# Two-layer deformable-attention transformer with sampled keys, learned position bias and MLP

A Trainium2 kernel in raw Bass, and a series of changes to it. Each change is traced through the code, then its result is given.

The kernel runs two layers over two images, which gives four segments of four head pairs, and walks them in 256 steps and a short tail on all engines at once. `plan()` assigns the stages of its slot tables to an engine and a step; stages of the next segment (convolution, offsets, bilinear sampling, keys and values) are threaded between the steps of the position-bias network of the current one. The PE writes three rotating double-bank PSUM pairs, whose turns are counted with `pair_filled` and `pair_emptied`, and two score banks, `scores[0]` and `scores[1]`. The scalar and vector engines empty the pairs, the sync engine moves features and reciprocals of the softmax sums through DRAM, and gpsimd clears buffers and widens the softmax maximum. Explicit semaphores order the engines, and `ordered` adds a wait between dependent instructions on one engine.

## The inputs

The reference program's inputs, by name, type and shape:

~~~text
x: float32 [2, 128, 32, 32]
L0_conv_bn1_g: float32 [128]
L0_conv_bn1_b: float32 [128]
L0_conv_bn2_g: float32 [128]
L0_conv_bn2_b: float32 [128]
L0_conv_qw: float32 [8, 16, 16]
L0_conv_kw: float32 [8, 16, 16]
L0_conv_vw: float32 [8, 16, 16]
L0_conv_out_w: float32 [128, 128]
L0_conv_out_b: float32 [128]
L0_conv_off_dw_w: float32 [16, 1, 6, 6]
L0_conv_off_dw_b: float32 [16]
L0_conv_off_pw_w: float32 [2, 16]
L0_conv_cpb_w1: float32 [2, 32]
L0_conv_cpb_b1: float32 [32]
L0_conv_cpb_w2: float32 [32, 32]
L0_conv_cpb_b2: float32 [32]
L0_conv_cpb_w3: float32 [32, 1]
L0_conv_cpb_b3: float32 [1]
L0_conv_mlp_w1: float32 [512, 128]
L0_conv_mlp_b1: float32 [512]
L0_conv_mlp_w2: float32 [128, 512]
L0_conv_mlp_b2: float32 [128]
L1_conv_bn1_g: float32 [128]
L1_conv_bn1_b: float32 [128]
L1_conv_bn2_g: float32 [128]
L1_conv_bn2_b: float32 [128]
L1_conv_qw: float32 [8, 16, 16]
L1_conv_kw: float32 [8, 16, 16]
L1_conv_vw: float32 [8, 16, 16]
L1_conv_out_w: float32 [128, 128]
L1_conv_out_b: float32 [128]
L1_conv_off_dw_w: float32 [16, 1, 6, 6]
L1_conv_off_dw_b: float32 [16]
L1_conv_off_pw_w: float32 [2, 16]
L1_conv_cpb_w1: float32 [2, 32]
L1_conv_cpb_b1: float32 [32]
L1_conv_cpb_w2: float32 [32, 32]
L1_conv_cpb_b2: float32 [32]
L1_conv_cpb_w3: float32 [32, 1]
L1_conv_cpb_b3: float32 [1]
L1_conv_mlp_w1: float32 [512, 128]
L1_conv_mlp_b1: float32 [512]
L1_conv_mlp_w2: float32 [128, 512]
L1_conv_mlp_b2: float32 [128]
~~~

## The kernel

This version passes the check below. Parts that the changes do not touch are left out, as marked.

~~~python
from contextlib import ExitStack
import numpy as np
import concourse.bass as bass
from concourse import mybir
F32 = mybir.dt.float32
F32R = mybir.dt.float32r
BF16 = mybir.dt.bfloat16
ALU = mybir.AluOpType
ACT = mybir.ActivationFunctionType
AX_X = mybir.AxisListType.X
LAYERS, B, C, H, W = 2, 2, 128, 32, 32
G, DH = 8, 16
HW = H * W
KS, DF = 6, 4
HD = WD = 8
NKV = HD * WD
HID = 32
FF = 4 * C
OFF_SCALE = 4.0
EPS = 1e-05
PAD = H + 2
SEGS = LAYERS * B
PAIRS = G // 2
UNITS = SEGS * PAIRS
ROWS = CT = 4
STRIDES = 8
PHASES = 2 * UNITS
UNIT_STEPS = 2 * STRIDES
SEG_STEPS = PAIRS * UNIT_STEPS
ALL_STEPS = SEGS * SEG_STEPS
HALF = HW // 2
CHUNKS = HW // 128
MLP_PARTS = FF // 128
UPS = MLP_PARTS // 2
H1_BUFS = 3
H2_BUFS = 2
RING = 3
PRODUCTS = ((0, 0), (0, 1), (0, 2), (1, 0), (1, 1), (2, 0))
FY_ROWS = len(PRODUCTS) * CT
BIAS_ROWS = (FY_ROWS, FY_ROWS + 1, FY_ROWS + 2)
VEC = ["bn1_g", "bn1_b", "bn2_g", "bn2_b", "out_b", "mlp_b2", "dw_b", "w1x", "w1y", "b1", "b3"]
# ... lines 42 to 47 left out
WCOLS = _at
MLP_AT = COLS["mlp_w1"][0]
EARLY = COLS["qw"][1]
CONST, _at = {}, 0
for _name, _n in [("ident", 128), ("gridq", W), ("gridkv", 2), ("neg_x", 1), ("neg_y", CHUNKS), ("ones", 32), ("own", 2),
                  ("part", 3), ("is_bias", 1), ("own_key", 128)]:
    CONST[_name] = (_at, _at + _n)
    _at += _n
CCOLS = _at
BEFORE_SLOTS = {
    ("dve", "norm1", 0): 28, ("pe", "q", 0): 28, ("act", "q_out", 0): 28, ("dve", "conv_products", 0): 31,
    ("dve", "conv_products", 1): 32,
    ("pe", "image_t", 0): 30, ("act", "image_t_out", 0): 30, ("dve", "conv_sum", 0): 33,
    ("dve", "conv_sum", 1): 34, ("act", "conv_gelu", 0): 33, ("pe", "offset", 0): 35,
    ("act", "offset_tanh", 0): 35, ("dve", "positions", 0): 38, ("pe", "spread", 0): 37,
    ("act", "features", 0): 37, ("act", "spread_out", 0): 37, ("dve", "features_sign", 0): 40,
    ("act", "distances", 0): 39, ("act", "distances", 1): 40, ("act", "distances", 2): 41,
    ("act", "distances", 3): 42, ("dve", "hats", 0): 43, ("dve", "hats", 1): 45,
    ("dve", "hat_products", 0): 46, ("dve", "hat_products", 1): 47, ("pe", "sample", 0): 48, ("dve", "sample_out", 0): 50,
    ("pe", "keys_values", 0): 51, ("act", "keys_values_out", 0): 51,
}
AFTER_SLOTS = {
    ("pe", "attend", 0): 5, ("act", "attend_out", 0): 5, ("dve", "reciprocal", 0): 9, ("dve", "divide", 0): 12,
    ("pe", "project", 0): 12, ("dve", "residual1", 0): 14, ("pe", "mlp_up", 0): 14, ("act", "mlp_gelu", 0): 14,
    ("pe", "mlp_up", 1): 15, ("act", "mlp_gelu", 1): 15, ("pe", "mlp_down", 0): 17, ("dve", "residual2", 0): 19,
}
SOFTMAX_SLOTS = {("pe", "scores_t"): 2, ("dve", "score_max"): 4, ("pool", "widen_max"): 3,
                 ("pe", "max_off"): 4, ("act", "exp"): 4}
TERMS_SLOT = 12
PROLOGUE = {
    "pe": ["q", "image_t", "offset", "spread", "u_rows"],
    "act": ["q_out", "image_t_out", "conv_gelu", "offset_tanh", "features", "spread_out"] + ["distances"] * 4,
    "dve": ["norm1", "w1y_rows", "conv_products", "conv_products", "conv_sum", "conv_sum", "positions", "features_sign",
            "fy_weights", "hats", "hats", "hidden_terms"],
}
LATE_SLOTS = {("dve", "hat_products", 0): 2, ("dve", "hat_products", 1): 2,
              ("pe", "sample", 0): 3, ("dve", "sample_out", 0): 4, ("pe", "keys_values", 0): 5,
              ("act", "keys_values_out", 0): 5}
LAST = 2 * SEGS - 1
PART = HALF // 2
TAIL_SLOTS = {
    ("dve", "invert_last", 0): 8, ("pe", "project_last", 0): 8, ("dve", "invert_last", 1): 9, ("pe", "project_last", 1): 10,
    ("dve", "residual1_last", 0): 10, ("pe", "up_last", 0): 11, ("act", "gelu_last", 0): 11,
    ("dve", "residual1_last", 1): 12, ("pe", "up_last", 1): 12, ("act", "gelu_last", 1): 12,
    ("pe", "down_last", 0): 13, ("dve", "residual2_last", 0): 13, ("pe", "down_last", 1): 14,
    ("dve", "residual2_last", 1): 14,
}
QK_STRIDE = 6
def plan():
    at = {e: {} for e in ("pe", "act", "dve", "pool")}
    parts = {}
    for (engine, stage, part) in list(BEFORE_SLOTS) + list(AFTER_SLOTS):
        parts[engine, stage] = max(parts.get((engine, stage), 0), part + 1)
    def put(engine, step, stage, n):
        at[engine].setdefault(step, []).append((stage, n))
    for engine, stages in PROLOGUE.items():
        for k, stage in enumerate(stages):
            put(engine, -1, stage, stages[:k].count(stage))
    for (engine, stage, n), step in LATE_SLOTS.items():
        put(engine, step, stage, n)
    put("pe", 20, "u_rows", 1)
    put("dve", 21, "fy_weights", 1)
    for half in range(2 * SEGS):
        end = SEG_STEPS * (half // 2 + 1) - STRIDES * (1 - half % 2)
        for (engine, stage, part), step in AFTER_SLOTS.items():
            if half < LAST or stage == "attend":
                put(engine, end + step, stage, parts[engine, stage] * half + part)
    for (engine, stage, part), step in TAIL_SLOTS.items():
        put(engine, ALL_STEPS + step, stage, part)
    for phase in range(PHASES):
        for (engine, stage), step in SOFTMAX_SLOTS.items():
            put(engine, STRIDES * (phase + 1) + step, stage, phase)
    for unit in range(1, UNITS):
        put("dve", UNIT_STEPS * (unit - 1) + TERMS_SLOT, "hidden_terms", unit)
    for seg in range(1, SEGS):
        for (engine, stage, part), step in BEFORE_SLOTS.items():
            put(engine, SEG_STEPS * (seg - 1) + step, stage, parts[engine, stage] * seg + part)
    return at
PLAN = plan()
LAST_STEP = max(max(at) for at in PLAN.values())
RELEASES = {"up_last": MLP_PARTS, "spread": 2, "keys_values": 5, "attend": 2, "mlp_up": 2}
RING_STAGES = ("u_rows", "q", "image_t", "offset", "spread", "sample", "keys_values", "scores_t", "attend",
# ... lines 130 to 133 left out
    def fill(stage, n):
        pair = free.pop(0)
        before = emptied[pair]
        filled[pair] += 1
        emptied[pair] += RELEASES.get(stage, 1)
        place[stage, n] = (pair, filled[pair], before, emptied[pair])
        return pair
# ... lines 141 to 153 left out
PLACE = ring()
def build(nc, x_in, consts, weights, x_out, features_dram, fy_dram, reciprocals_dram):
    with ExitStack() as ctx:
        def sb(name, shape, dt=F32):
            return ctx.enter_context(nc.sbuf_tensor(name, shape, dt))
        def ps(name, n):
            return ctx.enter_context(nc.psum_tensor(name, [128, n], F32))
        def sem(name):
            return ctx.enter_context(nc.semaphore(name))
# ... lines 163 to 206 left out
        pairs = [ps(f"pair{k}", HW) for k in range(RING)]
        scores = [ps(f"scores{k}", HALF) for k in range(2)]
        const_loaded = sem("const_loaded")
        x_loaded = [sem(f"x_loaded{b}") for b in range(B)]
        early_loaded = [sem(f"early_loaded{l}") for l in range(LAYERS)]
        late_loaded = [sem(f"late_loaded{l}") for l in range(LAYERS)]
        setup_done = sem("setup_done")
        borders_zeroed = sem("borders_zeroed")
        ones_set = sem("ones_set")
        ones_stored = sem("ones_stored")
        xn_ready = sem("xn_ready")
        conv_multiplied = [sem(f"conv_multiplied{k}") for k in range(2)]
        conv_ready = sem("conv_ready")
        gelu_ready = sem("gelu_ready")
        pos_ready = sem("pos_ready")
        coord_ready = sem("coord_ready")
        first_abs_ready = sem("first_abs_ready")
        logs_ready = sem("logs_ready")
        feat_ready = sem("feat_ready")
        feat_stored = sem("feat_stored")
        fy_ready = sem("fy_ready")
        fy_stored = sem("fy_stored")
        hats_ready = sem("hats_ready")
# ... lines 230 to 233 left out
        fy_loaded = sem("fy_loaded")
        terms_ready = sem("terms_ready")
        w1y_ready = sem("w1y_ready")
        u_ready = sem("u_ready")
# ... lines 238 to 264 left out
        def w(l, name):
            a, b = COLS[name]
            return wts[l][:, a:b]
        def cst(name):
            a, b = CONST[name]
            return const[:, a:b]
        def bank(h):
            return slice(HALF * h, HALF * (h + 1))
        def last(part):
            return slice(HALF + PART * part, HALF + PART * (part + 1))
        def part_of(part):
            return slice(PART * part, PART * (part + 1))
        def pair_of(stage, n):
            return pairs[PLACE[stage, n][0]]
        def wait_filled(engine, stage, n):
            pair, filled, _, _ = PLACE[stage, n]
            engine.wait_ge(pair_filled[pair], filled)
        def wait_emptied(engine, stage, n):
            pair, _, _, emptied = PLACE[stage, n]
            engine.wait_ge(pair_emptied[pair], emptied)
        def conv_product(engine, seg, oy):
            q = qpad[seg % 2][:]
            taps = w(seg // B, "dw_w").rearrange("p (a k) -> p a k", a=1).broadcast_to([128, WD, KS * KS])\
                .rearrange("p o (a b) -> p o a b", a=KS)
            window = bass.AP(tensor=q.tensor, offset=q.offset + DF * oy * PAD,
                             ap=[q.ap[0], [DF, WD], [PAD, KS], [1, KS]])
            out = conv_prod[:, WD * oy:WD * (oy + 1)].rearrange("p o (a b) -> p o a b", a=KS)
            return engine.tensor_tensor(out, window, taps, ALU.mult)
        block = ctx.enter_context(nc.Block())
        @block.sync
        def _(sp):
# ... lines 296 to 309 left out
            def store_features(seg):
                sp.wait_ge(feat_ready, seg + 1)
                sp.dma_start(features_dram[seg].rearrange("c u k q -> k (c u) q"), feat[:]).then_inc(feat_stored, 16)
            def store_fy(seg, parts):
                for k, (part, _) in enumerate(PRODUCTS):
                    if part in parts:
                        sp.wait_ge(fy_ready, 3 * seg + part + 1)
                        sp.dma_start(fy_dram[seg, k], fy_part[part][:].rearrange("p u q -> p (u q)")).then_inc(fy_stored, 16)
            def load_features(unit):
                seg, pair, p = unit // PAIRS, unit % PAIRS, unit % 2
                sp.wait_ge(feat_stored, 16 * (seg + 1))
                if unit == 1:
                    sp.wait_ge(terms_ready, 2)
                if unit >= 2:
                    sp.wait_ge(h1_ready, UNIT_STEPS * (unit - 1))
# ... lines 325 to 342 left out
            def store_out(half):
                b, h = half // 2 % B, half % 2
                wait_emptied(sp, "mlp_down", half)
                sp.dma_start(x_out[b][:, bank(h)], x[b][:, bank(h)]).then_inc(out_stored, 16)
# ... lines 347 to 373 left out
            for part in range(2):
                sp.wait_ge(last_out_ready, part + 1)
                sp.dma_start(x_out[B - 1][:, last(part)], x[B - 1][:, last(part)]).then_inc(out_stored, 16)
            sp.wait_ge(out_stored, 16 * (2 * B + 1))
        @block.gpsimd
        def _(pool):
            def widen_max(phase):
                wait_emptied(pool, "scores_t", phase)
                if phase:
                    pool.wait_ge(max_taken_off, phase)
                pool.tensor_copy(neg_max_wide[:], neg_max[phase % 2][:].unsqueeze(2).broadcast_to([128, CHUNKS, NKV]))\
                    .then_inc(max_widened, 1)
            stages = {"widen_max": widen_max}
            for p in range(2):
                pool.memset(qpad[p][:], 0.0).then_inc(borders_zeroed, 1)
            pool.memset(fy[0][:], 1.0).then_inc(ones_set, 1)
            for g in range(LAST_STEP + 1):
                for name, n in PLAN["pool"].get(g, []):
                    stages[name](n)
        @block.scalar
        def _(act):
            def relu2(g, j):
                wait_filled(act, "z", 2 * g + j)
                if g >= H2_BUFS:
                    act.wait_ge(bias_added, g - H2_BUFS + 1 + j)
                emptied("z", 2 * g + j, act.activation(h2[j][g % H2_BUFS][:].rearrange("p r n -> p (r n)"),
                                                       pair_of("z", 2 * g + j)[:], ACT.Relu))
            def copy_scores(phase):
# ... lines 402 to 405 left out
                if seg:
                    wait_filled(act, "attend", 2 * (seg - 1) + h)
                act.activation(probs[:, unit % PAIRS, bank(h)], scores[phase % 2][:], ACT.Identity, bias=w(seg // B, "b3"))\
                    .then_inc(scores_copied, 1)
            def ordered(ins):
                ordered.n += 1
                ins.then_inc(act_order, 1)
                act.wait_ge(act_order, ordered.n)
            ordered.n = 0
            def emptied(stage, n, ins):
                ins.then_inc(pair_emptied[PLACE[stage, n][0]], 1)
            def q_out(seg):
                if seg < 2:
                    act.wait_ge(borders_zeroed, 2)
                wait_filled(act, "q", seg)
                inner = qpad[seg % 2][:, 1:H + 1, 1:W + 1]
                emptied("q", seg, act.activation(inner, pair_of("q", seg)[:].rearrange("p (y x) -> p y x", y=H), ACT.Copy))
            def image_t_out(seg):
                wait_filled(act, "image_t", seg)
                emptied("image_t", seg, act.activation(image_t[:].rearrange("p k c -> p (k c)"), pair_of("image_t", seg)[:],
                                                       ACT.Copy))
            def conv_gelu(seg):
                act.wait_ge(conv_ready, 2 * (seg + 1))
                act.activation(conv_act[:], conv[:], ACT.Gelu, bias=w(seg // B, "dw_b")).then_inc(gelu_ready, 1)
            def offset_tanh(seg):
                wait_filled(act, "offset", seg)
                emptied("offset", seg, act.activation(tanh[:].rearrange("p c u -> p (c u)"),
                                                      pair_of("offset", seg)[:, 0:2 * PAIRS], ACT.Tanh))
            def features(seg):
                if seg:
                    act.wait_ge(pos_ready, seg + 1)
                    ordered(act.activation(pos_abs[:], pos[:], ACT.Abs))
                    act.wait_ge(feat_stored, 16 * seg)
                    act.wait_ge(fy_ready, 3 * seg)
                    act.activation(pos_sign[:], pos[:], ACT.Sign).then_inc(logs_ready, 1)
                else:
                    ordered(act.activation(conv_act[:, 0:1], cst("ones")[:, 0:1], ACT.Ln, bias=1.0))
                    act.wait_ge(first_abs_ready, 1)
                act.activation(pos_log[:], pos_abs[:], ACT.Ln, bias=1.0).then_inc(logs_ready, 1)
            def spread_out(seg):
                wait_filled(act, "spread", seg)
                here = pair_of("spread", seg)
                emptied("spread", seg, act.activation(hat_x[:], here[:, bank(0)], ACT.Abs, bias=cst("neg_x")))
                emptied("spread", seg, act.activation(key_y, here[:, bank(1)], ACT.Copy))
            def distances(n):
                wait_emptied(act, "spread", n // 4)
                for k in (2 * (n % 4), 2 * (n % 4) + 1):
                    act.activation(hat_y[:, k], key_y, ACT.Abs, bias=cst("neg_y")[:, k:k + 1]).then_inc(distances_ready, 1)
            def attend_out(half):
                wait_filled(act, "attend", half)
                here, h = pair_of("attend", half), half % 2
                emptied("attend", half, act.activation(att_den[:, bank(h)], here[:, bank(0)], ACT.Copy))
                emptied("attend", half, act.activation(att_sum[:, bank(h)], here[:, bank(1)], ACT.Copy))
            def keys_values_out(seg):
                wait_filled(act, "keys_values", seg)
                here = pair_of("keys_values", seg)
                for u in range(PAIRS):
                    rows = slice(32 * u, 32 * (u + 1))
                    emptied("keys_values", seg, act.activation(keys_t[seg % 2][rows, u], here[rows, 0:128], ACT.Copy,
                                                               scale=DH ** -0.5))
                emptied("keys_values", seg, act.activation(values[seg % 2][:], here[:, HALF:HALF + C], ACT.Copy))
            def exp(phase):
                unit, h = phase // 2, phase % 2
                act.wait_ge(max_taken_off, phase + 1)
                act.activation(probs[:, unit % PAIRS, bank(h)], scores[phase % 2][:], ACT.Exp, bias=w(unit // PAIRS // B, "b3"))\
                    .then_inc(exp_ready, 1)
            def mlp_gelu(n):
                half, part = n // UPS, n % UPS
                wait_filled(act, "mlp_up", n)
                for k in range(2):
                    c = 2 * part + k
                    emptied("mlp_up", n, act.activation(mlp_h[:, c, bank(half % 2)], pair_of("mlp_up", n)[:, bank(k)], ACT.Gelu,
                                                        bias=w(half // 2 // B, "mlp_b1")[:, c:c + 1]))
            def gelu_last(part):
                for c in range(MLP_PARTS):
                    act.wait_ge(last_up, MLP_PARTS * part + c // 2 * 2 + 2)
                    emptied("up_last", part, act.activation(mlp_h[:, c, last(part)], pair_of("up_last", part)[:, PART * c:PART * (c + 1)],
                                                            ACT.Gelu, bias=w(LAYERS - 1, "mlp_b1")[:, c:c + 1]))
            stages = {"q_out": q_out, "gelu_last": gelu_last, "image_t_out": image_t_out, "conv_gelu": conv_gelu,
                      "offset_tanh": offset_tanh, "features": features, "spread_out": spread_out,
                      "distances": distances, "attend_out": attend_out,
                      "keys_values_out": keys_values_out, "exp": exp,
                      "mlp_gelu": mlp_gelu}
            act.wait_ge(setup_done, 1)
            ordered(act.activation(conv_act[:, 0:1], keys_t[0][:, 0, 0:1], ACT.Gelu))
            act.wait_ge(const_loaded, 16)
            act.wait_ge(early_loaded[0], 16)
            for name, n in PLAN["act"][-1]:
                stages[name](n)
            for g in range(LAST_STEP + 1):
                if g == SEG_STEPS // 2:
                    act.wait_ge(early_loaded[1], 16)
# ... lines 498 to 501 left out
                if g > STRIDES and g % STRIDES == 1 and g <= ALL_STEPS + 1:
                    copy_scores(g // STRIDES - 1)
                for name, n in PLAN["act"].get(g, []):
                    stages[name](n)
        @block.vector
        def _(dve):
            def ordered(ins):
                ordered.n += 1
                ins.then_inc(dve_order, 1)
                dve.wait_ge(dve_order, ordered.n)
            ordered.n = 0
            def emptied(stage, n, ins):
                ins.then_inc(pair_emptied[PLACE[stage, n][0]], 1)
            def first_layer(g):
# ... lines 516 to 518 left out
                if g % UNIT_STEPS == 0:
                    dve.wait_ge(terms_ready, 2 * (unit + 1))
                ys = slice(H // 2 * h, H // 2 * (h + 1))
                dve.tensor_tensor(h1[g % H1_BUFS][:].rearrange("p c (y x) -> p c y x", x=W),
# ... lines 523 to 525 left out
            def norm1(seg):
# ... lines 527 to 532 left out
                if seg:
                    dve.wait_ge(distances_ready, CHUNKS * seg)
                dve.tensor_scalar(xn[:], x[b][:], scale[:, l, 0:1], w(l, "bn1_b"), ALU.mult, ALU.add)\
                    .then_inc(xn_ready, 1)
            def conv_products(n):
                seg, part = n // 2, n % 2
                wait_emptied(dve, "q", seg)
                for oy in range(HD // 2 * part, HD // 2 * (part + 1)):
                    conv_product(dve, seg, oy).then_inc(conv_multiplied[part], 1)
            def conv_sum(n):
                seg, part = n // 2, n % 2
                dve.wait_ge(conv_multiplied[part], HD // 2 * (seg + 1))
                if seg >= 1:
                    dve.wait_ge(gelu_ready, seg)
                s = slice(NKV // 2 * part, NKV // 2 * (part + 1))
                dve.tensor_reduce(conv[:, s], conv_prod[:, s], AX_X, ALU.add).then_inc(conv_ready, 1)
            def positions(seg):
                wait_emptied(dve, "offset", seg)
                if seg >= 1:
                    wait_filled(dve, "spread", seg - 1)
                    dve.wait_ge(logs_ready, 2 * seg)
                for xy in range(2):
                    ordered(dve.tensor_scalar(coord[:, 0, PAIRS * xy:PAIRS * (xy + 1)], tanh[:, xy], OFF_SCALE,
                                              cst("gridkv")[:, xy:xy + 1], ALU.mult, ALU.add))
                ordered(dve.tensor_scalar(coord[:, 1], coord[:, 0], 2.0, 1.0 / (HD - 1), ALU.mult, ALU.mult))
                ordered(dve.tensor_scalar(coord[:, 2], coord[:, 1], -1.0, None, ALU.add))
                dve.tensor_tensor(pos[:], cst("gridq").unsqueeze(1).broadcast_to([128, 2 * PAIRS, W]),
                                  coord[:, 2].unsqueeze(2).broadcast_to([128, 2 * PAIRS, W]), ALU.subtract)\
                    .then_inc(pos_ready, 1)
                if seg == 0:
                    dve.wait_ge(pos_ready, 1)
                    dve.scalar_tensor_tensor(out=pos_abs[:], in0=pos[:], scalar=-1.0, in1=pos[:], op0=ALU.mult, op1=ALU.max)\
                        .then_inc(first_abs_ready, 1)
                    dve.tensor_scalar(pos_sign[:], pos[:], 0.0, 2.0, ALU.is_ge, ALU.mult).then_inc(logs_ready, 1)
                ordered(dve.tensor_scalar(coord[:, 1], coord[:, 2], 1.0, W / 2.0, ALU.add, ALU.mult))
                dve.tensor_scalar(coord[:, 3], coord[:, 1], -0.5, None, ALU.add).then_inc(coord_ready, 1)
            def features_sign(seg):
                dve.wait_ge(logs_ready, 2 * (seg + 1))
                if seg:
                    dve.tensor_tensor(feat[:], pos_sign[:], pos_log[:], ALU.mult).then_inc(feat_ready, 1)
                else:
                    dve.scalar_tensor_tensor(out=feat[:], in0=pos_sign[:], scalar=-1.0, in1=pos_log[:], op0=ALU.add, op1=ALU.mult)\
                        .then_inc(feat_ready, 1)
                dve.wait_ge(feat_ready, seg + 1)
                if seg:
                    dve.wait_ge(fy_stored, 16 * len(PRODUCTS) * seg)
                y = feat[:, PAIRS:2 * PAIRS]
                dve.tensor_copy(fy_part[0][:], y).then_inc(fy_ready, 1)
                dve.wait_ge(fy_ready, 3 * seg + 1)
                ordered(dve.tensor_tensor(fy_rest[:], y, fy_part[0][:], ALU.subtract))
                dve.tensor_copy(fy_part[1][:], fy_rest[:]).then_inc(fy_ready, 1)
                dve.wait_ge(fy_ready, 3 * seg + 2)
                dve.tensor_tensor(fy_part[2][:], fy_rest[:], fy_part[1][:], ALU.subtract).then_inc(fy_ready, 1)
            def w1y_rows(l):
                dve.wait_ge(late_loaded[l], 16)
                if l:
                    wait_filled(dve, "u_rows", l - 1)
                dve.tensor_scalar(w1y_of_key[:], cst("own_key"), w(l, "w1y"), None, ALU.mult).then_inc(w1y_ready, 1)
            def fy_weights(l):
                wait_filled(dve, "u_rows", l)
                ins = dve.scalar_tensor_tensor(out=u_full[:], in0=w(l, "b2_row"), scalar=cst("is_bias"),
# ... lines 594 to 603 left out
                dve.scalar_tensor_tensor(out=u_rows[l][:], in0=u_part[2][:], scalar=cst("part")[:, 2:3], in1=u_rest[:],
                                         op0=ALU.mult, op1=ALU.add).then_inc(u_ready, 1)
                if l == 0:
                    w1y_rows(1)
            def hats(n):
                dve.wait_ge(distances_ready, CHUNKS // 2 * (n + 1))
                if n % 2 == 0:
                    dve.tensor_scalar(hat_x[:], hat_x[:], 1.0, 1.0, ALU.min, ALU.subtract).then_inc(hat_x_ready, 1)
                    dve.wait_ge(hat_x_ready, n // 2 + 1)
                y = hat_y[:, 4 * (n % 2):4 * (n % 2) + 4]
                dve.tensor_scalar(y, y, 1.0, 1.0, ALU.min, ALU.subtract).then_inc(hats_ready, 1)
            def hat_products(n):
                seg, part = n // 2, n % 2
                dve.wait_ge(hats_ready, 2 * seg + 1 + part)
                for k in range(CHUNKS // 2 * part, CHUNKS // 2 * (part + 1)):
                    dve.tensor_tensor(bilinear[:, k], hat_y[:, k], hat_x[:], ALU.mult).then_inc(bilinear_ready[part], 1)
            def sample_out(seg):
                wait_filled(dve, "sample", seg)
                if seg >= 1:
                    wait_filled(dve, "keys_values", seg - 1)
                emptied("sample", seg, dve.tensor_tensor(
                    sampled[:], pair_of("sample", seg)[:, 0:128].rearrange("p (h k) -> p h k", h=2),
                    cst("own").unsqueeze(2).broadcast_to([128, 2, NKV]), ALU.mult))
            def hidden_terms(unit):
                l, p = unit // PAIRS // B, unit % 2
                dve.wait_ge(feat_loaded[p], 16 * ROWS * (unit // 2 + 1))
                dve.tensor_scalar(hx[p], hx[p], w(l, "w1x"), w(l, "b1"), ALU.mult, ALU.add).then_inc(terms_ready, 1)
                dve.tensor_scalar(hy[p], hy[p], w(l, "w1y"), -1.0, ALU.mult, ALU.mult).then_inc(terms_ready, 1)
            def score_max(phase):
                wait_filled(dve, "scores_t", phase)
                if phase >= 2:
                    dve.wait_ge(max_widened, phase - 1)
                emptied("scores_t", phase, dve.tensor_reduce(
                    neg_max[phase % 2][:], pair_of("scores_t", phase)[:, 0:HALF].rearrange("p (n j) -> p n j", j=NKV), AX_X,
                    ALU.max, negate=True))
            def reciprocal(half):
                dve.wait_ge(sums_packed, 16 * (half + 1))
                dve.reciprocal(packed_sums[:], packed_sums[:]).then_inc(reciprocal_ready, 1)
            def divide(half):
                here = bank(half % 2)
                dve.wait_ge(reciprocals_spread, 16 * (half + 1))
                wait_emptied(dve, "attend", half)
                if half // 2 + 1 < SEGS:
                    dve.wait_ge(distances_ready, CHUNKS * (half // 2 + 2))
                dve.tensor_tensor(attended[:, here], att_sum[:, here], att_den[:, here], ALU.mult).then_inc(attended_ready, 1)
            def residual1(half):
                l, b, here = half // 2 // B, half // 2 % B, bank(half % 2)
# ... lines 651 to 657 left out
            def residual2(half):
                l, b, here = half // 2 // B, half // 2 % B, bank(half % 2)
                wait_filled(dve, "mlp_down", half)
                emptied("mlp_down", half, dve.scalar_tensor_tensor(
                    out=x[b][:, here], in0=pair_of("mlp_down", half)[:, 0:HALF], scalar=w(l, "mlp_b2"), in1=x[b][:, here],
                    op0=ALU.add, op1=ALU.add))
            def invert_last(part):
                here = pair_of("attend", LAST)
                dve.wait_ge(last_sums_ready, 1)
                dve.reciprocal(att_den[:, last(part)], here[:, part_of(part)]).then_inc(last_inverted, 1)
                dve.wait_ge(last_inverted, part + 1)
                wait_filled(dve, "attend", LAST)
                emptied("attend", LAST, dve.tensor_tensor(attended[:, last(part)], here[:, last(part)], att_den[:, last(part)],
                                                          ALU.mult))
            def residual1_last(part):
                dve.wait_ge(last_projected, part + 1)
                here = x[B - 1][:, last(part)]
                ordered(dve.scalar_tensor_tensor(out=here, in0=scores[part][:, 0:PART], scalar=w(LAYERS - 1, "out_b"),
                                                 in1=here, op0=ALU.add, op1=ALU.add))
                dve.tensor_scalar(xn2[:, last(part)], here, scale[:, LAYERS - 1, 1:2], w(LAYERS - 1, "bn2_b"), ALU.mult, ALU.add)\
                    .then_inc(last_xn2_ready, 1)
            def residual2_last(part):
                dve.wait_ge(last_down, part + 1)
                here = x[B - 1][:, last(part)]
                dve.scalar_tensor_tensor(out=here, in0=scores[part][:, 0:PART], scalar=w(LAYERS - 1, "mlp_b2"),
                                         in1=here, op0=ALU.add, op1=ALU.add).then_inc(last_out_ready, 1)
            def set_up(l):
                dve.wait_ge(early_loaded[l], 16)
                for k, name in ((0, "bn1_g"), (1, "bn2_g")):
                    ordered(dve.tensor_scalar(scale[:, l, k:k + 1], w(l, name), float(1.0 / np.sqrt(1.0 + EPS)), None,
                                              ALU.mult))
# ... lines 689 to 694 left out
            ordered(dve.memset(keys_t[0][:], 0.0))
            dve.memset(keys_t[1][:], 0.0).then_inc(setup_done, 1)
            dve.wait_ge(const_loaded, 16)
            ordered(dve.tensor_copy(ident_r[:], cst("ident")))
# ... lines 699 to 708 left out
        def _(pe):
            def key_rows(r):
                return slice(32 * r, 32 * (r + 1))
            def z_of(g, r):
                return pair_of("z", 2 * g + r // 2)[:, bank(r % 2)]
            def correction(g, r, **flags):
                unit, h, t = g // UNIT_STEPS, g // STRIDES % 2, g % STRIDES
                y = fy[unit // PAIRS % 2][key_rows(r), t, unit % PAIRS, H // 2 * h:H // 2 * (h + 1)]
                return pe.matmul(z_of(g, r), u_rows[unit // PAIRS // B][key_rows(r)],
                                 y.unsqueeze(2).broadcast_to([32, H // 2, W]), **flags)
# ... lines 719 to 765 left out
            def turn(stage, n):
                pair, _, before, _ = PLACE[stage, n]
                if before:
                    pe.wait_ge(pair_emptied[pair], before)
            def filled(stage, n, ins):
                ins.then_inc(pair_filled[PLACE[stage, n][0]], 1)
            def u_of_layer(l):
                pe.wait_ge(late_loaded[l], 16)
                pe.wait_ge(w1y_ready, l + 1)
                turn("u_rows", l)
                filled("u_rows", l, pe.matmul(pair_of("u_rows", l)[:, 0:128], w1y_of_key[:], w(l, "w2"), start=True, stop=True))
            def q(seg):
                pe.wait_ge(xn_ready, seg + 1)
                turn("q", seg)
                for h in range(2):
                    ins = pe.matmul(pair_of("q", seg)[:, bank(h)], w(seg // B, "qw"), xn[:, bank(h)], start=True, stop=True)
                filled("q", seg, ins)
            def image_transpose(seg):
                turn("image_t", seg)
                for k in range(CHUNKS):
                    s = slice(128 * k, 128 * (k + 1))
                    ins = pe.transpose(pair_of("image_t", seg)[:, s], xn[:, s], cst("ident"))
                filled("image_t", seg, ins)
            def offset(seg):
                pe.wait_ge(gelu_ready, seg + 1)
                turn("offset", seg)
                pw = w(seg // B, "pw").rearrange("p (h n) -> p h n", h=2)
                for h in range(2):
                    ins = pe.matmul(pair_of("offset", seg)[NKV * h:NKV * (h + 1), 0:2 * PAIRS], conv_act[:], pw[:, h],
                                    start=True, stop=True)
                filled("offset", seg, ins)
            def spread(seg):
                pe.wait_ge(coord_ready, seg + 1)
                turn("spread", seg)
                for n in range(2 * PAIRS):
                    ins = pe.matmul(pair_of("spread", seg)[:, 128 * n:128 * (n + 1)],
                                    coord[:, 3, n:n + 1].broadcast_to([128, 128]), cst("ident"), start=True, stop=True)
                filled("spread", seg, ins)
            def sample(seg):
                wait_emptied(pe, "image_t", seg)
                for k in range(2):
                    pe.wait_ge(bilinear_ready[k], 4 * (seg + 1))
                turn("sample", seg)
                for k in range(CHUNKS):
                    for u in range(PAIRS):
                        ins = pe.matmul(pair_of("sample", seg)[32 * u:32 * (u + 1), 0:128],
                                        image_t[:, k, 32 * u:32 * (u + 1)],
                                        bilinear[:, k, 128 * u:128 * (u + 1)], start=k == 0, stop=k == CHUNKS - 1)
                filled("sample", seg, ins)
            def keys_values(seg):
                wait_emptied(pe, "sample", seg)
                turn("keys_values", seg)
                s = sampled[:].rearrange("p h k -> p (h k)")
                here = pair_of("keys_values", seg)
                pe.matmul(here[:, 0:128], w(seg // B, "kw"), s, start=True, stop=True)
                filled("keys_values", seg, pe.matmul(here[:, HALF:HALF + C], s, w(seg // B, "vw"), start=True, stop=True))
            def scores_transpose(phase):
                unit, h = phase // 2, phase % 2
                pe.wait_ge(scores_copied, phase + 1)
                turn("scores_t", phase)
                for k in range(CHUNKS // 2):
                    s = slice(128 * k, 128 * (k + 1))
                    ins = pe.transpose(pair_of("scores_t", phase)[:, s], probs[:, unit % PAIRS, bank(h)][:, s], cst("ident"))
                filled("scores_t", phase, ins)
            def max_off(phase):
                pe.wait_ge(max_widened, phase + 1)
                for k in range(CHUNKS // 2):
                    ins = pe.matmul(scores[phase % 2][:, 128 * k:128 * (k + 1)],
                                    neg_max_wide[:, 2 * k:2 * (k + 1)].rearrange("p n j -> p (n j)"),
                                    ident_r[:], start=False, stop=True, skip_group_check=True)
                ins.then_inc(max_taken_off, 1)
            def attend(half):
                seg, h = half // 2, half % 2
# ... lines 839 to 847 left out
            def project(half):
                pe.wait_ge(attended_ready, half + 1)
                turn("project", half)
                filled("project", half, pe.matmul(pair_of("project", half)[:, 0:HALF], w(half // 2 // B, "out_w"),
                                                  attended[:, bank(half % 2)], start=True, stop=True))
# ... lines 853 to 869 left out
            def project_last(part):
                pair, _, _, emptied = PLACE["attend", LAST]
                pe.wait_ge(pair_emptied[pair], emptied - 1 + part)
                pe.wait_ge(exp_ready, PHASES - 1 + part)
                pe.matmul(scores[part][:, 0:PART], w(LAYERS - 1, "out_w"), attended[:, last(part)], start=True, stop=True,
                          skip_group_check=True).then_inc(last_projected, 1)
            def up_last(part):
                pe.wait_ge(last_xn2_ready, part + 1)
                turn("up_last", part)
                for c in range(MLP_PARTS):
                    pe.matmul(pair_of("up_last", part)[:, PART * c:PART * (c + 1)], w(LAYERS - 1, "mlp_w1")[:, 128 * c:128 * (c + 1)],
                              xn2[:, last(part)], start=True, stop=True, skip_group_check=True).then_inc(last_up, 1)
            def down_last(part):
                pair, _, _, emptied = PLACE["up_last", part]
                for c in range(MLP_PARTS):
                    pe.wait_ge(pair_emptied[pair], emptied - MLP_PARTS + 1 + c)
                    ins = pe.matmul(scores[part][:, 0:PART], w(LAYERS - 1, "mlp_w2")[:, 128 * c:128 * (c + 1)],
                                    mlp_h[:, c, last(part)], start=c == 0, stop=c == MLP_PARTS - 1, skip_group_check=True)
                ins.then_inc(last_down, 1)
            stages = {"project_last": project_last, "up_last": up_last, "down_last": down_last, "u_rows": u_of_layer, "q": q, "image_t": image_transpose, "offset": offset, "spread": spread,
                      "sample": sample, "keys_values": keys_values, "scores_t": scores_transpose, "max_off": max_off,
                      "attend": attend, "project": project, "mlp_up": mlp_up, "mlp_down": mlp_down}
            def keep_busy(n):
                for _ in range(n):
                    pe.matmul(scores[1][:], keys_t[0][:, 0], keys_t[0][:].rearrange("p u k -> p (u k)"), start=True, stop=True)
            pe.wait_ge(setup_done, 1)
            keep_busy(4)
            pe.wait_ge(const_loaded, 16)
            pe.wait_ge(early_loaded[0], 16)
            for name, n in PLAN["pe"][-1]:
                stages[name](n)
            pe.wait_ge(terms_ready, 1)
            keep_busy(4)
            for g in range(LAST_STEP + 1):
                if g == SEG_STEPS // 2:
                    pe.wait_ge(early_loaded[1], 16)
                    pe.wait_ge(late_loaded[1], 16)
                if g <= ALL_STEPS:
                    corrections(g)
                if g < ALL_STEPS:
                    layer2(g)
                for name, n in PLAN["pe"].get(g, []):
                    stages[name](n)
                if 1 <= g <= ALL_STEPS + 1:
                    layer3(g)
                    if (g - 1) % STRIDES == QK_STRIDE:
                        queries_keys((g - 1) // STRIDES)
def lay_out_weights(get):
    out = np.zeros((128, WCOLS), np.float32)
    def put(name, a):
        lo, hi = COLS[name]
        out[:, lo:hi] = np.reshape(a, (128, hi - lo))
    for name in ("bn1_g", "bn1_b", "bn2_g", "bn2_b", "out_b", "mlp_b2"):
        put(name, get(name))
    put("dw_b", np.tile(get("off_dw_b"), G))
    put("w1x", np.tile(get("cpb_w1")[0], ROWS))
    put("w1y", np.tile(get("cpb_w1")[1], ROWS))
    put("b1", np.tile(get("cpb_b1"), ROWS))
    put("b2_row", np.broadcast_to(np.tile(get("cpb_b2"), CT), (128, 128)))
    put("b3", np.tile(get("cpb_b3"), 128))
    put("mlp_b1", get("mlp_b1").reshape(MLP_PARTS, 128).T)
    put("dw_w", np.tile(get("off_dw_w").reshape(DH, KS * KS), (G, 1)))
# ... lines 932 to 956 left out
    def put(name, a):
        lo, hi = CONST[name]
        out[:, lo:hi] = a
# ... lines 960 to 977 left out
def kernel(**inputs):
# ... lines 979 to 986 left out
    args = [nc.dram_tensor(n, a.shape, F32, kind="ExternalInput").ap() for n, a in arrays.items()]
    out = nc.dram_tensor("out_dram", (B, C, HW), F32, kind="ExternalOutput").ap()
    features = nc.dram_tensor("features_dram", (SEGS, 2, PAIRS, 2 * NKV, W), F32, kind="Internal").ap()
    fy_rows = nc.dram_tensor("fy_dram", (SEGS, 8, 128, PAIRS * H), BF16, kind="Internal").ap()
    reciprocals = nc.dram_tensor("reciprocals_dram", (2 * SEGS, G, HALF), F32, kind="Internal").ap()
# ... lines 992 to 995 left out
~~~

## The check

Each version is built for the chip and then run in the instruction-level simulator with its race detector on. The run must end, and the outputs must be finite and agree with the reference within bounds. A version can fail by a data race (a PSUM bank conflict among them), a semaphore race, a deadlock, NaN or inf, wrong values, a read of memory that it has not written, or a refusal by the build. The simulator fills memory that was never written with NaN and refuses most reads of bytes that still belong to an earlier tile.

## Change 1, to the kernel above

~~~diff
--- before.py
+++ after.py
@@ -795,7 +795,7 @@
                                     start=True, stop=True)
                 filled("offset", seg, ins)
             def spread(seg):
-                pe.wait_ge(coord_ready, seg + 1)
+                pe.wait_ge(pos_ready, seg + 1)
                 turn("spread", seg)
                 for n in range(2 * PAIRS):
                     ins = pe.matmul(pair_of("spread", seg)[:, 128 * n:128 * (n + 1)],
~~~

The PE's spread function now waits for pos_ready, where it waited for coord_ready, before its matmuls read coord[:, 3]. Two things are to be checked: whether coord[:, 3] of a segment is completely written by the time pos_ready reaches seg + 1, and whether positions of the next segment overwrites coord only after spread has finished reading it.

In `positions` the DVE writes `coord[:, 0]`, `coord[:, 1]` and `coord[:, 2]`, and then the `tensor_tensor` into `pos[:]` carries `.then_inc(pos_ready, 1)`. In segment 0 the DVE next stops at `dve.wait_ge(pos_ready, 1)`, computes `pos_abs` and `pos_sign`, rewrites `coord[:, 1]`, and only then writes `coord[:, 3]` with `.then_inc(coord_ready, 1)`.

One increment of `pos_ready` thus releases the PE and the DVE together, with four DVE instructions to go up to and including the first write of `coord[:, 3]`. In segment 0 `turn("spread", seg)` does not hold the PE back: the pairs filled before are those of `q`, `image_t` and `offset`, their readers stand in order on the scalar engine, and `positions` has already passed `wait_emptied(dve, "offset", seg)`.

For the next segment, `wait_filled(dve, "spread", seg - 1)` precedes every write of `coord`, and that count rides on the last of the eight matmuls, so the overwrite is safe. The first read is not: in segment 0 the matmuls take `coord[:, 3, n:n + 1]` while it has never been written.

Verdict: it reads memory that it has not written, or goes out of bounds.

Result: the version read memory that it had not written, or went out of bounds.

~~~text
RuntimeError: Attempt to read data for sbuf tensor coord (id: 20) accessed memory that's uninitialized
~~~

## Change 2, to the kernel above

This one passes the check and is taken as given; a later change starts from it.

~~~diff
--- before.py
+++ after.py
@@ -889,17 +889,11 @@
             stages = {"project_last": project_last, "up_last": up_last, "down_last": down_last, "u_rows": u_of_layer, "q": q, "image_t": image_transpose, "offset": offset, "spread": spread,
                       "sample": sample, "keys_values": keys_values, "scores_t": scores_transpose, "max_off": max_off,
                       "attend": attend, "project": project, "mlp_up": mlp_up, "mlp_down": mlp_down}
-            def keep_busy(n):
-                for _ in range(n):
-                    pe.matmul(scores[1][:], keys_t[0][:, 0], keys_t[0][:].rearrange("p u k -> p (u k)"), start=True, stop=True)
-            pe.wait_ge(setup_done, 1)
-            keep_busy(4)
             pe.wait_ge(const_loaded, 16)
             pe.wait_ge(early_loaded[0], 16)
             for name, n in PLAN["pe"][-1]:
                 stages[name](n)
-            pe.wait_ge(terms_ready, 1)
-            keep_busy(4)
+            pe.wait_ge(setup_done, 1)
             for g in range(LAST_STEP + 1):
                 if g == SEG_STEPS // 2:
                     pe.wait_ge(early_loaded[1], 16)
~~~

## Change 3, on top of change 2

~~~diff
--- before.py
+++ after.py
@@ -71,7 +71,7 @@
     ("pe", "project", 0): 12, ("dve", "residual1", 0): 14, ("pe", "mlp_up", 0): 14, ("act", "mlp_gelu", 0): 14,
     ("pe", "mlp_up", 1): 15, ("act", "mlp_gelu", 1): 15, ("pe", "mlp_down", 0): 17, ("dve", "residual2", 0): 19,
 }
-SOFTMAX_SLOTS = {("pe", "scores_t"): 2, ("dve", "score_max"): 4, ("pool", "widen_max"): 3,
+SOFTMAX_SLOTS = {("pe", "scores_t"): 2, ("dve", "score_max"): 4, ("act", "widen_max"): 3,
                  ("pe", "max_off"): 4, ("act", "exp"): 4}
 TERMS_SLOT = 12
 PROLOGUE = {
@@ -94,7 +94,7 @@
 }
 QK_STRIDE = 6
 def plan():
-    at = {e: {} for e in ("pe", "act", "dve", "pool")}
+    at = {e: {} for e in ("pe", "act", "dve")}
     parts = {}
     for (engine, stage, part) in list(BEFORE_SLOTS) + list(AFTER_SLOTS):
         parts[engine, stage] = max(parts.get((engine, stage), 0), part + 1)
@@ -377,19 +377,9 @@
             sp.wait_ge(out_stored, 16 * (2 * B + 1))
         @block.gpsimd
         def _(pool):
-            def widen_max(phase):
-                wait_emptied(pool, "scores_t", phase)
-                if phase:
-                    pool.wait_ge(max_taken_off, phase)
-                pool.tensor_copy(neg_max_wide[:], neg_max[phase % 2][:].unsqueeze(2).broadcast_to([128, CHUNKS, NKV]))\
-                    .then_inc(max_widened, 1)
-            stages = {"widen_max": widen_max}
             for p in range(2):
                 pool.memset(qpad[p][:], 0.0).then_inc(borders_zeroed, 1)
             pool.memset(fy[0][:], 1.0).then_inc(ones_set, 1)
-            for g in range(LAST_STEP + 1):
-                for name, n in PLAN["pool"].get(g, []):
-                    stages[name](n)
         @block.scalar
         def _(act):
             def relu2(g, j):
@@ -432,15 +422,12 @@
                 emptied("offset", seg, act.activation(tanh[:].rearrange("p c u -> p (c u)"),
                                                       pair_of("offset", seg)[:, 0:2 * PAIRS], ACT.Tanh))
             def features(seg):
+                act.wait_ge(pos_ready, seg + 1)
+                ordered(act.activation(pos_abs[:], pos[:], ACT.Abs))
                 if seg:
-                    act.wait_ge(pos_ready, seg + 1)
-                    ordered(act.activation(pos_abs[:], pos[:], ACT.Abs))
                     act.wait_ge(feat_stored, 16 * seg)
                     act.wait_ge(fy_ready, 3 * seg)
-                    act.activation(pos_sign[:], pos[:], ACT.Sign).then_inc(logs_ready, 1)
-                else:
-                    ordered(act.activation(conv_act[:, 0:1], cst("ones")[:, 0:1], ACT.Ln, bias=1.0))
-                    act.wait_ge(first_abs_ready, 1)
+                act.activation(pos_sign[:], pos[:], ACT.Sign).then_inc(logs_ready, 1)
                 act.activation(pos_log[:], pos_abs[:], ACT.Ln, bias=1.0).then_inc(logs_ready, 1)
             def spread_out(seg):
                 wait_filled(act, "spread", seg)
@@ -464,6 +451,12 @@
                     emptied("keys_values", seg, act.activation(keys_t[seg % 2][rows, u], here[rows, 0:128], ACT.Copy,
                                                                scale=DH ** -0.5))
                 emptied("keys_values", seg, act.activation(values[seg % 2][:], here[:, HALF:HALF + C], ACT.Copy))
+            def widen_max(phase):
+                wait_emptied(act, "scores_t", phase)
+                if phase:
+                    act.wait_ge(max_taken_off, phase)
+                act.activation(neg_max_wide[:], neg_max[phase % 2][:].unsqueeze(2).broadcast_to([128, CHUNKS, NKV]), ACT.Copy)\
+                    .then_inc(max_widened, 1)
             def exp(phase):
                 unit, h = phase // 2, phase % 2
                 act.wait_ge(max_taken_off, phase + 1)
@@ -484,7 +477,7 @@
             stages = {"q_out": q_out, "gelu_last": gelu_last, "image_t_out": image_t_out, "conv_gelu": conv_gelu,
                       "offset_tanh": offset_tanh, "features": features, "spread_out": spread_out,
                       "distances": distances, "attend_out": attend_out,
-                      "keys_values_out": keys_values_out, "exp": exp,
+                      "keys_values_out": keys_values_out, "exp": exp, "widen_max": widen_max,
                       "mlp_gelu": mlp_gelu}
             act.wait_ge(setup_done, 1)
             ordered(act.activation(conv_act[:, 0:1], keys_t[0][:, 0, 0:1], ACT.Gelu))
@@ -556,23 +549,14 @@
                                               cst("gridkv")[:, xy:xy + 1], ALU.mult, ALU.add))
                 ordered(dve.tensor_scalar(coord[:, 1], coord[:, 0], 2.0, 1.0 / (HD - 1), ALU.mult, ALU.mult))
                 ordered(dve.tensor_scalar(coord[:, 2], coord[:, 1], -1.0, None, ALU.add))
+                ordered(dve.tensor_scalar(coord[:, 1], coord[:, 2], 1.0, W / 2.0, ALU.add, ALU.mult))
+                ordered(dve.tensor_scalar(coord[:, 3], coord[:, 1], -0.5, None, ALU.add))
                 dve.tensor_tensor(pos[:], cst("gridq").unsqueeze(1).broadcast_to([128, 2 * PAIRS, W]),
                                   coord[:, 2].unsqueeze(2).broadcast_to([128, 2 * PAIRS, W]), ALU.subtract)\
                     .then_inc(pos_ready, 1)
-                if seg == 0:
-                    dve.wait_ge(pos_ready, 1)
-                    dve.scalar_tensor_tensor(out=pos_abs[:], in0=pos[:], scalar=-1.0, in1=pos[:], op0=ALU.mult, op1=ALU.max)\
-                        .then_inc(first_abs_ready, 1)
-                    dve.tensor_scalar(pos_sign[:], pos[:], 0.0, 2.0, ALU.is_ge, ALU.mult).then_inc(logs_ready, 1)
-                ordered(dve.tensor_scalar(coord[:, 1], coord[:, 2], 1.0, W / 2.0, ALU.add, ALU.mult))
-                dve.tensor_scalar(coord[:, 3], coord[:, 1], -0.5, None, ALU.add).then_inc(coord_ready, 1)
             def features_sign(seg):
                 dve.wait_ge(logs_ready, 2 * (seg + 1))
-                if seg:
-                    dve.tensor_tensor(feat[:], pos_sign[:], pos_log[:], ALU.mult).then_inc(feat_ready, 1)
-                else:
-                    dve.scalar_tensor_tensor(out=feat[:], in0=pos_sign[:], scalar=-1.0, in1=pos_log[:], op0=ALU.add, op1=ALU.mult)\
-                        .then_inc(feat_ready, 1)
+                dve.tensor_tensor(feat[:], pos_sign[:], pos_log[:], ALU.mult).then_inc(feat_ready, 1)
                 dve.wait_ge(feat_ready, seg + 1)
                 if seg:
                     dve.wait_ge(fy_stored, 16 * len(PRODUCTS) * seg)
@@ -795,7 +779,7 @@
                                     start=True, stop=True)
                 filled("offset", seg, ins)
             def spread(seg):
-                pe.wait_ge(coord_ready, seg + 1)
+                pe.wait_ge(pos_ready, seg + 1)
                 turn("spread", seg)
                 for n in range(2 * PAIRS):
                     ins = pe.matmul(pair_of("spread", seg)[:, 128 * n:128 * (n + 1)],
~~~

The change moves widen_max from gpsimd to the scalar engine, gives features and features_sign one path for all segments, and has positions finish coord before pos, with spread waiting on pos_ready. Two things are to be checked: whether coord[:, 3] is complete before pos_ready releases spread, and whether score_max can always be reached while the scalar engine waits in widen_max.

`positions` now issues six `ordered` instructions on `coord`, each followed by a wait on `dve_order`; the sixth writes `coord[:, 3]`. The `tensor_tensor` with `.then_inc(pos_ready, 1)` comes after them. When `pos_ready` reaches seg + 1, `coord[:, 3]` has landed, and `wait_filled(dve, "spread", seg - 1)` still guards the next overwrite. `features` posts `logs_ready` twice per segment, as `2 * (seg + 1)` needs.

Let G = 8(phase + 1). The scalar engine waits in `widen_max` at step G+3 for `score_max` at DVE step G+4. That needs `scores_t` at PE step G+2, released by `copy_scores` at G+1, and from phase 2 on an older `widen_max`. In the version it starts from, `exp` at G+4 already waited on this chain.

Of the planned stages only `offset_tanh` (35) and `keys_values_out` (51) fall newly behind the wait. Their fills follow `scores_t` at 34 and 50, and `positions` at 38 follows `score_max` at 36. `first_layer` at G+4 reuses the `h1` buffer of G+1, whose `layer2` precedes `scores_t`. `relu2` from step G+4 on reads `z` pairs that the PE fills after `scores_t`. No circle closes.

Verdict: it passes the check.

Result: the version passed the check.

## Change 4, on top of change 3

~~~diff
--- before.py
+++ after.py
@@ -58,8 +58,8 @@
     ("dve", "norm1", 0): 28, ("pe", "q", 0): 28, ("act", "q_out", 0): 28, ("dve", "conv_products", 0): 31,
     ("dve", "conv_products", 1): 32,
     ("pe", "image_t", 0): 30, ("act", "image_t_out", 0): 30, ("dve", "conv_sum", 0): 33,
-    ("dve", "conv_sum", 1): 34, ("act", "conv_gelu", 0): 33, ("pe", "offset", 0): 35,
-    ("act", "offset_tanh", 0): 35, ("dve", "positions", 0): 38, ("pe", "spread", 0): 37,
+    ("dve", "conv_sum", 1): 34, ("act", "conv_gelu", 0): 33, ("pe", "offset", 0): 36,
+    ("act", "offset_tanh", 0): 36, ("dve", "positions", 0): 38, ("pe", "spread", 0): 37,
     ("act", "features", 0): 37, ("act", "spread_out", 0): 37, ("dve", "features_sign", 0): 40,
     ("act", "distances", 0): 39, ("act", "distances", 1): 40, ("act", "distances", 2): 41,
     ("act", "distances", 3): 42, ("dve", "hats", 0): 43, ("dve", "hats", 1): 45,
@@ -106,7 +106,7 @@
     for (engine, stage, n), step in LATE_SLOTS.items():
         put(engine, step, stage, n)
     put("pe", 20, "u_rows", 1)
-    put("dve", 21, "fy_weights", 1)
+    put("dve", 22, "fy_weights", 1)
     for half in range(2 * SEGS):
         end = SEG_STEPS * (half // 2 + 1) - STRIDES * (1 - half % 2)
         for (engine, stage, part), step in AFTER_SLOTS.items():
@@ -219,8 +219,6 @@
         conv_ready = sem("conv_ready")
         gelu_ready = sem("gelu_ready")
         pos_ready = sem("pos_ready")
-        coord_ready = sem("coord_ready")
-        first_abs_ready = sem("first_abs_ready")
         logs_ready = sem("logs_ready")
         feat_ready = sem("feat_ready")
         feat_stored = sem("feat_stored")
~~~

The change schedules offset and offset_tanh at slot 36 and the second fy_weights at step 22, each one step later, and removes the coord_ready and first_abs_ready semaphores. Two things are to be checked: whether the pair held by u_rows until fy_weights is emptied without a circular wait, and whether the pairs ring() assigns around the later offset are emptied before their next turn.

The PE fills the pair for `u_rows` of layer 1 at step 20, and `fy_weights` reads it at DVE step 22. To get there the DVE passes `score_max` at 20, which needs `scores_t` at PE step 18, and `first_layer` at 22, which writes `h1[22 % 3]`, the buffer of step 19. `layer2(19)` and that `scores_t` stand ahead of `u_rows` in the PE's program, so no later turn can hold the DVE up. Layer 1 begins at step 128.

At slot 36 `plan()` puts `max_off` ahead of `offset` and `exp` ahead of `offset_tanh`. `exp` needs `max_off`; that needs `widen_max` (35), then `score_max` (36), then `scores_t` (34). All of the PE's part precedes `offset`.

The step asks for two `z` pairs and one for `offset`, which is `RING = 3`; `max_off` writes `scores`. `fill` stores `before = emptied[pair]` and `turn` waits for it; `offset` owes one release and `offset_tanh` posts one. `positions` at 38 waits for that release. `features` and `spread` wait on `pos_ready`, so the two removed semaphores order nothing.

Verdict: it passes the check.

Result: the version passed the check.
